# A change to a kernel

A Trainium2 kernel in Tile. Each change is traced through the code before it is run; then its result is given, and at the end why.

## The inputs

The reference program's inputs, by name, type and shape:

~~~text
x: float32 [3125, 256]
src: int32 [53125]
dst: int32 [53125]
edge_attr_3: float32 [53125, 3]
edge_type_8: int32 [53125]
L0_gnn_Wl1: float32 [256, 256]
L0_gnn_Wr1: float32 [256, 256]
L0_gnn_att1: float32 [4, 64]
L0_gnn_b1: float32 [256]
L0_gnn_Wl2: float32 [256, 256]
L0_gnn_Wr2: float32 [256, 256]
L0_gnn_att2: float32 [1, 256]
L0_gnn_b2: float32 [256]
L0_ffn_W_fx: float32 [256, 512]
L0_ffn_b_fx: float32 [512]
L0_ffn_W_x: float32 [256, 512]
L0_ffn_b_x: float32 [512]
L0_ffn_W_slice: float32 [64, 64]
L0_ffn_b_slice: float32 [64]
L0_ffn_W_q: float32 [64, 64]
L0_ffn_W_k: float32 [64, 64]
L0_ffn_W_v: float32 [64, 64]
L0_ffn_W_out: float32 [512, 256]
L0_ffn_b_out: float32 [256]
L0_ffn_temperature: float32 [1, 8, 1, 1]
L1_gnn_weight: float32 [8, 256, 256]
L1_gnn_h_bias: float32 [256]
L1_gnn_loop_weight: float32 [256, 256]
L1_ffn_W_gat: float32 [256, 16]
L1_ffn_att_src: float32 [4, 4]
L1_ffn_att_dst: float32 [4, 4]
L1_ffn_b_gat: float32 [16]
L1_ffn_ln_gamma: float32 [16]
L1_ffn_ln_beta: float32 [16]
L1_ffn_W1: float32 [4, 256, 512]
L1_ffn_b1: float32 [4, 512]
L1_ffn_W2: float32 [4, 512, 256]
L1_ffn_b2: float32 [4, 256]
L1_ffn_edge_index: int32 [2, 65536]
L2_gnn_W1: float32 [256, 256]
L2_gnn_b1: float32 [256]
L2_gnn_W2: float32 [256, 256]
L2_gnn_b2: float32 [256]
L2_ffn_router_w: float32 [32, 256]
L2_ffn_router_b: float32 [32]
L2_ffn_W1: float32 [32, 256, 64]
L2_ffn_b1: float32 [32, 64]
L2_ffn_W2: float32 [32, 64, 256]
L2_ffn_b2: float32 [32, 256]
L3_gnn_W: float32 [256, 256]
L3_gnn_a_src: float32 [8, 32]
L3_gnn_a_dst: float32 [8, 32]
L3_gnn_edge_W: float32 [256, 3]
L3_gnn_edge_b: float32 [256]
L3_gnn_bias: float32 [256]
L3_ffn_Wg: float32 [256, 8]
L3_ffn_bg: float32 [8]
L3_ffn_W1: float32 [8, 256, 1024]
L3_ffn_b1: float32 [8, 1024]
L3_ffn_W2: float32 [8, 1024, 256]
L3_ffn_b2: float32 [8, 256]
~~~

## The kernel

This version passes the check below. Parts that the changes do not touch are left out, as marked.

~~~python
import math
from contextlib import ExitStack
from types import SimpleNamespace
import concourse.bass as bass
import concourse.tile as tile
from concourse import mybir
from concourse._compat import with_exitstack
from concourse.masks import make_identity
F32 = mybir.dt.float32
BF16 = mybir.dt.bfloat16
I32 = mybir.dt.int32
AF = mybir.ActivationFunctionType
ALU = mybir.AluOpType
AX = mybir.AxisListType
PSUM = bass.MemoryType.PSUM
DRAM = bass.MemoryType.DRAM
P = 128
D = 256
KD = D // P
N = 3125
NT = (N + P - 1) // P
NP = NT * P
LAST = N - (NT - 1) * P
BIG = 1.0e30
# ... lines 25 to 32 left out
def parts(tc, a, k, X, XNT):
    nc = tc.nc
    dram, ident, ident_b, lane, ones = k.dram, k.ident, k.ident_b, k.lane, k.ones
# ... lines 36 to 57 left out
        with tc.tile_pool(name="tp", bufs=4, space=PSUM) as tp:
# ... lines 59 to 66 left out
    def layernorm(into=None):
        with tc.tile_pool(name="ln", bufs=1) as lp:
            xn = into if into is not None else lp.tile([P, NT, D], F32, name="xn")
            st = lp.tile([P, NT, 6], F32, name="ln_st")
            mv = lp.tile([P, NT, 2], F32, name="ln_mv")
# ... lines 72 to 81 left out
    def node_matmul(ps, t, w, cols):
        for k in range(KD):
            nc.tensor.matmul(ps, XNT[:, k, t * P : (t + 1) * P], w[:, k, cols],
                             start=(k == 0), stop=(k == KD - 1))
    def edge_places(name, keep, sp, sw, pp, src, dst, parts, extra):
        n_edges = dst.shape[0]
        J = n_edges // parts
# ... lines 89 to 100 left out
        t_i = sp.tile([parts, J], I32, name="t_i")
        nc.vector.tensor_single_scalar(t_i, d_i, P - 1, op=ALU.bitwise_and)
        nc.vector.tensor_copy(rec[:, :, 1], t_i)
        nc.vector.tensor_single_scalar(t_i, d_i, 7, op=ALU.logical_shift_right)
# ... lines 105 to 107 left out
        nc.vector.tensor_scalar(past, d_i, float(N), None, op0=ALU.is_ge)
# ... lines 109 to 114 left out
        for b in range(NT):
            eq = sw.tile([parts, J], F32, name="eq")
            nc.vector.tensor_scalar(eq, w_f, float(b), None, op0=ALU.is_equal)
            nc.vector.tensor_reduce(cnt[:, b : b + 1], eq, AX.X, ALU.add)
        before = sp.tile([P, P], F32, name="before")
# ... lines 120 to 137 left out
        nc.vector.tensor_scalar(pos, w_f, float(NT), DROPPED, op0=ALU.is_ge, op1=ALU.mult)
        for b in range(NT):
            eq = sw.tile([parts, J], F32, name="eq")
# ... lines 141 to 148 left out
        nc.gpsimd.iota(tile_no, pattern=[[1, TW]], base=0, channel_multiplier=0,
                       allow_small_or_imprecise_dtypes=True)
# ... lines 151 to 173 left out
    def sort_edges(name, keep, src, dst, parts, extra):
        T = n_edge_tiles(dst.shape[0])
        with tc.tile_pool(name=name + "_k", bufs=1) as kp:
            with tc.tile_pool(name=name + "_p", bufs=1) as sp, tc.tile_pool(name=name + "_w", bufs=2) as sw, \
# ... lines 178 to 182 left out
    def route_places(pool):
        src, dst = a["L1_ffn_edge_index"][0], a["L1_ffn_edge_index"][1]
        with tc.tile_pool(name="route_p", bufs=1) as sp, tc.tile_pool(name="route_w", bufs=2) as sw, \
# ... lines 186 to 200 left out
        for engine, ins in zip(engines, behind):
# ... lines 202 to 208 left out
    def gather(pool, table, width, idx, name="g"):
# ... lines 210 to 219 left out
    def softmax_edges(T, rec, win, table, width, H, C1, dst_feat, dst_w, logits, M, O, psum,
# ... lines 221 to 223 left out
        with tc.tile_pool(name="eg", bufs=LAG * STEPS + 2) as eg, \
                tc.tile_pool(name="ew", bufs=LAG * STEPS) as ew:
# ... lines 226 to 228 left out
            def steps(t):
# ... lines 230 to 234 left out
                pen = ew.tile([P, P], BF16, name="pen")
# ... lines 236 to 281 left out
                if H == 1:
                    last = nc.vector.scalar_tensor_tensor(ob, ob, ex[:, 1:2], ag, op0=ALU.mult, op1=ALU.add)
                else:
                    nc.vector.tensor_mul(ob, ob, spread(ex[:, H:], [P, H, C1]))
                    last = nc.vector.tensor_add(ob, ob, ag)
# ... lines 287 to 292 left out
    def sum_edges(T, rec, win, table, idx_word, acc, width, count=False):
        with tc.tile_pool(name="sg", bufs=6) as sg, tc.tile_pool(name="sw", bufs=3) as sw, \
# ... lines 295 to 309 left out
    def first_of(pool, s, best, iota_e, E, name):
        oh = pool.tile([P, NT, E], F32, name=name)
        at = pool.tile([P, NT], F32, name=name + "_at")
# ... lines 313 to 317 left out
    def places(pool, E):
        iota_e = pool.tile([P, NT, E], F32, name="iota_e")
        nc.gpsimd.iota(iota_e, pattern=[[0, NT], [1, E]], base=0, channel_multiplier=0,
                       allow_small_or_imprecise_dtypes=True)
# ... lines 322 to 344 left out
        with tc.tile_pool(name="rt", bufs=2, space=PSUM) as rp:
# ... lines 346 to 351 left out
    def moe(E, F, gates, w1, b1, w2, b2):
        FC = F // P
        with tc.tile_pool(name="mw", bufs=2) as mw, tc.tile_pool(name="mc", bufs=1) as mc:
# ... lines 355 to 359 left out
            with tc.tile_pool(name="mps", bufs=3, space=PSUM) as mps, tc.tile_pool(name="mh", bufs=2) as mh:
# ... lines 361 to 364 left out
                for e in range(E):
# ... lines 366 to 369 left out
                    for c, n in CHUNKS:
                        ht = mh.tile([P, FC, 512], F32, name="ht")
# ... lines 372 to 385 left out
    def gatv2(wl, wr, att, H, rec, win, T, O):
        C = D // H
        table = dram.tile([NP, H * (C + 1)], F32, name=f"gat{H}")
        with tc.tile_pool(name="gp", bufs=1) as gp:
# ... lines 390 to 400 left out
            with tc.tile_pool(name="gw", bufs=2) as gw, tc.tile_pool(name="gps", bufs=2, space=PSUM) as gps:
# ... lines 402 to 420 left out
    def layer_gatv2(rec, win, T):
        layernorm()
        with tc.tile_pool(name="l0", bufs=1) as lp, tc.tile_pool(name="l0w", bufs=2) as lw:
# ... lines 424 to 440 left out
        with tc.tile_pool(name="l0", bufs=1) as lp, tc.tile_pool(name="l0w", bufs=2) as lw:
# ... lines 442 to 450 left out
    def layer_slices():
        H, C, INNER = 8, 64, 512
        PR = H // 2
        with tc.tile_pool(name="sc", bufs=1) as sc, tc.tile_pool(name="sk", bufs=2) as sk:
# ... lines 455 to 478 left out
            with tc.tile_pool(name="tkp", bufs=1, space=PSUM) as tkp, \
                    tc.tile_pool(name="slp", bufs=1, space=PSUM) as slp:
                tk = [tkp.tile([P, P + 1], F32, name=f"tk{c}") for c in range(PR)]
                for c0, n in CHUNKS:
# ... lines 483 to 489 left out
                    for i in range(n // P):
# ... lines 491 to 512 left out
                        rows = P if t < NT - 1 else LAST
# ... lines 514 to 522 left out
            at = sc.tile([P, PR, C], F32, name="at")
            vs = sc.tile([P, PR, P], F32, name="vs")
            with tc.tile_pool(name="atp", bufs=1, space=PSUM) as atp:
                for c in range(PR):
# ... lines 527 to 536 left out
                    for w, nm in ((wq, "qt"), (wk, "kt")):
                        ps = atp.tile([P, P], F32, name="a_ps", bufs=2)
                        nc.tensor.matmul(ps, w, tbt, start=True, stop=True)
                        s_ = sk.tile([P, P], F32, name=nm)
# ... lines 541 to 586 left out
    def layer_rgcn(rec, win, T, deg):
        R = 8
        layernorm()
        table = dram.tile([R * NP, D], F32, name="rel")
        with tc.tile_pool(name="rc", bufs=1) as rc, tc.tile_pool(name="rw", bufs=2) as rw:
# ... lines 592 to 597 left out
            acc = rc.tile([P, NT, D + 1], F32, name="acc")
# ... lines 599 to 621 left out
    def gat_gates(gc, O, hg, tmp, rows):
        H, C = 4, 4
        HC = H * C
        S = [P, NT, HC]
# ... lines 626 to 648 left out
    def layer_gat_moe(rec, win, T):
        H, C = 4, 4
        HC = H * C
        WID = H * (C + 1) + H
        layernorm()
        table = dram.tile([NP, WID], F32, name="gmoe")
        with tc.tile_pool(name="gc", bufs=1) as gc:
            wg = kxn(a["L1_ffn_W_gat"], HC, gc, "wg")
            rows = {k: row(a["L1_ffn_" + k], HC, gc, k)
# ... lines 658 to 691 left out
    def layer_gcn(rec, win, T, deg):
        with tc.tile_pool(name="nc_", bufs=1) as cp, tc.tile_pool(name="ncw", bufs=2) as cw:
            XN = cp.tile([P, NT, D], F32, name="XN")
            layernorm(XN)
            dinv = root(cp, deg, [P, NT], 1e-6, "dinv")
            acc = cp.tile([P, NT, D], F32, name="acc")
            def conv(i):
                table = dram.tile([NP, D], F32, name=f"gcn{i}")
# ... lines 700 to 728 left out
    def layer_switch():
        E, H = 32, 64
        PR = E // 2
        with tc.tile_pool(name="wc", bufs=1) as wc:
# ... lines 733 to 742 left out
            rw = kxn(a["L2_ffn_router_w"], E, wc, "rws")
# ... lines 744 to 756 left out
            pen = wc.tile([E, NP], F32, name="pens")
            nc.vector.tensor_scalar(pen, pt, -1.0, BIG, op0=ALU.add, op1=ALU.mult)
            with tc.tile_pool(name="wps", bufs=3, space=PSUM) as wps, tc.tile_pool(name="wh", bufs=2) as wh:
                for c, n in CHUNKS:
                    ht = wh.tile([P, PR, 512], F32, name="hts")
# ... lines 762 to 777 left out
    def layer_gat_attr(rec, win, T):
        H, C = 8, 32
        WID = H * (C + 1) + H
        layernorm()
        table = dram.tile([NP, WID], F32, name="gattr")
        with tc.tile_pool(name="ac", bufs=1) as ac:
# ... lines 784 to 795 left out
            with tc.tile_pool(name="aw", bufs=3) as aw, tc.tile_pool(name="aps", bufs=2, space=PSUM) as aps:
# ... lines 797 to 837 left out
    def layer_moe():
        E = 8
        with tc.tile_pool(name="fc", bufs=1) as fc:
# ... lines 841 to 851 left out
def general(tc, a, out, k):
    nc = tc.nc
    with tc.tile_pool(name="gconst", bufs=1) as const:
        X = const.tile([P, NT, D], F32, name="X")
        XNT = const.tile([P, KD, NP], F32, name="XNT")
# ... lines 857 to 860 left out
        def main_extra(sp, rec, rec_i, s_i, J):
# ... lines 862 to 866 left out
            at = sp.tile([parts, J, 3], F32, name="attr")
# ... lines 868 to 876 left out
        with tc.tile_pool(name="rtp", bufs=1) as rtp:
# ... lines 878 to 886 left out
E = 53125
EP = 125
EJ = E // EP
RW = 6
C4 = 4
def profile():
# ... lines 893 to 897 left out
    for g in range(NT):
        d = 1
        while True:
            tail = max(1.0 - sum(p[:d]), 0.0)
# ... lines 902 to 907 left out
KS = profile()
OFF = [sum(KS[:g]) for g in range(NT)]
TOT = sum(KS)
DC = KS[0] + 3
BATCH = 5
# ... lines 913 to 919 left out
def scatter(tc, group, table, idx, in_, **bounds):
    s = tc.nc.gpsimd.indirect_dma_start(out=table, out_offset=index(idx), in_=in_, in_offset=None, **bounds)
    tc.declare_no_dep(s.ins, group=group, reason="each node has a row of its own")
    tc.add_to_no_dep_group(group, s.ins)
def pipeline(tc, seq, bufs, lead, fetch, steps, tail):
    at = SimpleNamespace(fetched=0, step=0, live=0, tails=[])
    n = len(seq)
    def turn():
        for _ in range(2):
# ... lines 929 to 961 left out
def norm_stats(nc, f, pool, xs, name):
    n = len(xs)
    st = pool.tile([P, n, 6], F32, name=name + "_st")
    mv = pool.tile([P, n, 2], F32, name=name + "_mv")
    for i, x in enumerate(xs):
        nc.vector.bn_stats(st[:, i, :], x)
        nc.vector.bn_aggr(mv[:, i, :], st[:, i, :])
    var = pool.tile([P, n], F32, name=name + "_var")
    nc.vector.tensor_scalar_add(var, mv[:, :, 1], 1e-5)
    return mv, f.root(pool, var, [P, n], 1e-12, name)
def prologue(tc, a, k):
    nc, dram, ident, ones = tc.nc, k.dram, k.ident, k.ones
# ... lines 974 to 978 left out
    with tc.tile_pool(name="pr", bufs=1) as pr, tc.tile_pool(name="prw", bufs=3) as prw, \
# ... lines 980 to 985 left out
        X = pr.tile([P, NT, D], F32, name="X0")
# ... lines 987 to 990 left out
        nc.gpsimd.iota(n_f, pattern=[[P, NT]], base=0, channel_multiplier=1,
                       allow_small_or_imprecise_dtypes=True)
        cls_f = pr.tile([P, DC], F32, name="cls_f")
        nc.gpsimd.iota(cls_f, pattern=[[1, DC]], base=0, channel_multiplier=0,
                       allow_small_or_imprecise_dtypes=True)
        before = pr.tile([P, P], F32, name="before")
# ... lines 997 to 1012 left out
        S = pr.tile([P, NT + 1], F32, name="S")
        nc.vector.memset(S[:, NT:], float(E))
        for b in range(0, NT, BATCH):
            less = prw.tile([P, BATCH, EJ], F32, name="less", bufs=2)
            for i in range(BATCH):
                t = b + i
                rows = prw.tile([P, EJ], I32, name="rows", bufs=6)
# ... lines 1020 to 1023 left out
        up = pr.tile([P, P], F32, name="up")
# ... lines 1025 to 1033 left out
        nc.vector.tensor_scalar(real, n_f, float(N), None, op0=ALU.is_lt)
# ... lines 1035 to 1075 left out
        for g in range(NT - 1, -1, -1):
            nc.vector.memset(least[:, KS[g] + 1 : KS[g] + 2], float(NP - P * g))
        over = pr.tile([P, DC], F32, name="over")
# ... lines 1079 to 1082 left out
        fall = pr.tile([EP, EJ - 1], F32, name="fall")
        nc.vector.tensor_tensor(fall, d_i[:, 1:], d_i[:, :-1], ALU.is_lt)
        nc.vector.tensor_reduce(bad[:EP, 1:2], fall, AX.X, ALU.add)
# ... lines 1086 to 1093 left out
        rec_i = rec.bitcast(I32)
        s_i = pr.tile([EP, EJ], I32, name="s_i")
        nc.sync.dma_start(s_i, a["src"].rearrange("(p j) -> p j", j=EJ))
        ty = pr.tile([EP, EJ], I32, name="ty")
        nc.sync.dma_start(ty, a["edge_type_8"].rearrange("(p j) -> p j", j=EJ))
        at = pr.tile([EP, EJ, 3], F32, name="attr")
        nc.sync.dma_start(at, a["edge_attr_3"].rearrange("(p j) w -> p j w", j=EJ))
# ... lines 1101 to 1107 left out
        nc.scalar.copy(rec[:, :, 2:5], at)
# ... lines 1109 to 1112 left out
        for s, n in enumerate(("Wl1", "Wr1")):
            nc.sync.dma_start(wlr[:, s, :, :D], a["L0_gnn_" + n].rearrange("(k p) n -> p k n", p=P))
            with_scores(nc, pr, wlr[:, s], att, 4, f"ws{s}")
        mv, r = norm_stats(nc, f, pr, [X[:, t, :] for t in range(NT)], "ln0")
        for t in range(NT):
            xn = prw.tile([P, D], F32, name="xn0")
            nc.vector.tensor_scalar(xn, X[:, t, :], mv[:, t, 0:1], r[:, t : t + 1],
                                    op0=ALU.subtract, op1=ALU.mult)
            ps = prq.tile([P, KD, P], F32, name="tp0")
            for c in range(KD):
                nc.tensor.transpose(ps[:, c, :], xn[:, c * P : (c + 1) * P], ident)
            xt = prw.tile([P, KD, P], F32, name="xt0")
            nc.scalar.copy(xt, ps)
            rr = prw.tile([P, RR], F32, name="rr0")
            for s in range(2):
# ... lines 1128 to 1130 left out
                nc.scalar.copy(rr[:, s * W4 : (s + 1) * W4], ps)
            nc.gpsimd.tensor_copy(rr[:, 2 * W4 :], X[:, t, :])
            nc.sync.dma_start(k.R1[t * P : (t + 1) * P, :], rr)
            nc.sync.dma_start(k.T1[t * P : (t + 1) * P, :], rr[:, :W4])
        f.route_places(pr)
@with_exitstack
def quick(ctx: ExitStack, tc: tile.TileContext, a: dict, out: bass.AP, k):
    nc, dram, ident, ones = tc.nc, k.dram, k.ident, k.ones
    q = ctx.enter_context(tc.tile_pool(name="q", bufs=1))
    X = q.tile([P, NT, D], F32, name="X")
    XNT = q.tile([P, KD, NP], F32, name="XNT")
    f = parts(tc, a, k, X, XNT)
    PR = q.tile([P, NT, 4], F32, name="PR")
    nc.sync.dma_start(PR, k.perm_d.rearrange("(t p) w -> p t w", p=P))
    PRi = PR.bitcast(I32)
# ... lines 1146 to 1153 stand in the diff
    zeros = q.tile([P, D], F32, name="zeros")
    nc.vector.memset(zeros, 0.0)
    zero = zeros[0:1, :]
    def pid(g):
        return PRi[:, g, 0:1]
    def table_of(name, width, rows=NP + 1):
        t = dram.tile([rows, width], F32, name=name)
        nc.sync.dma_start(t[NP : NP + 1, :], zero[:, :width])
        return t
    def batches():
        return [range(b, b + BATCH) for b in range(0, NT, BATCH)]
    def to_columns(pool, psum, x, into):
        ps = psum.tile([P, KD, P], F32, name="tps", bufs=2)
        for c in range(KD):
            nc.tensor.transpose(ps[:, c, :], x[:, c * P : (c + 1) * P], ident)
        nc.scalar.copy(into, ps)
    def norm_pieces(pool, psum, gs, into=None):
        mv, r = norm_stats(nc, f, pool, [X[:, g, :] for g in gs], "ln")
        yield 0
        for i, g in enumerate(gs):
            xn = into[:, g, :] if into is not None else pool.tile([P, D], F32, name="xn")
            nc.vector.tensor_scalar(xn, X[:, g, :], mv[:, i, 0:1], r[:, i : i + 1],
                                    op0=ALU.subtract, op1=ALU.mult)
            to_columns(pool, psum, xn, XNT[:, :, g * P : (g + 1) * P])
            yield 0
    def normed(pool, psum, gs, into=None):
        for _ in norm_pieces(pool, psum, gs, into):
            pass
    def token_tables(name, choices, n_exp, rows):
        T = (choices * NP + n_exp * (rows - 1)) // rows
        tin, tout = (dram.tile([T * rows, D], F32, name=f"{name}_{s}") for s in ("in", "out"))
        nc.scalar.dma_start(tin.rearrange("(r p) d -> p r d", p=P),
                            zeros[:, None, :].to_broadcast([P, T * rows // P, D]))
        return T, tin, tout
    def expert_places(pool, psum, ohs, n_exp, rows, T, pos_i):
        M = NT * len(ohs)
        S = [P, n_exp, M]
        oh = pool.tile(S, F32, name="pl_oh")
        for i, o in enumerate(ohs):
# ... lines 1193 to 1196 left out
        before = pool.tile([P, P], F32, name="pl_before")
        nc.gpsimd.affine_select(out=before, in_=ones, pattern=[[1, P]], compare_op=ALU.is_gt,
                                fill=0.0, base=0, channel_multiplier=-1)
# ... lines 1200 to 1207 left out
        n_i = pool.tile([P, n_exp], I32, name="pl_ni")
        nc.vector.tensor_scalar_add(n_i, cps[:, 0, :], float(rows - 1))
        nc.vector.tensor_single_scalar(n_i, n_i, rows.bit_length() - 1, op=ALU.logical_shift_right)
# ... lines 1211 to 1214 left out
        base = pool.tile([P, n_exp], F32, name="pl_base")
        nc.vector.tensor_sub(base, ends, n_f)
        nc.vector.tensor_scalar(base, base, float(rows), -1.0, op0=ALU.mult, op1=ALU.add)
        nc.vector.tensor_add(base, base, cps[:, 1, :])
        nc.vector.tensor_add(pre, pre, base[:, :, None].to_broadcast(S))
# ... lines 1220 to 1225 left out
        nc.gpsimd.iota(tile_no, pattern=[[1, TW]], base=0, channel_multiplier=0,
                       allow_small_or_imprecise_dtypes=True)
# ... lines 1228 to 1245 left out
    def chunks(g, own=0):
        n = KS[g] + own
        return [(c, min(C4, n - c)) for c in range(0, n, C4)]
    def all_chunks(own=0):
        return [(g, c, n, c + n == KS[g] + own) for g in range(NT) for c, n in chunks(g, own)]
    def weigh(pool, psum, g, L, H, tiles, own=0):
        K = KS[g] + own
# ... lines 1253 to 1259 left out
        nc.vector.tensor_sub(L, L, mx[:, None, :].to_broadcast([P, K, H]))
        nc.scalar.activation(L, L, AF.Exp)
        yield 0
        den = pool.tile([P, H], F32, name="den")
        nc.vector.tensor_reduce(den, by_head, AX.X, ALU.add)
        acc = psum.tile([P, D], F32, name="acc", bufs=2)
        done = 0
        for (c, n), t in zip(chunks(g, own), tiles):
# ... lines 1268 to 1271 left out
            else:
                nc.vector.tensor_mul(wv[:, :n, :].rearrange("p s (h c) -> p s h c", h=H),
                                     t[:, :n, :D].rearrange("p s (h c) -> p s h c", h=H),
                                     L[:, c : c + n, :, None].to_broadcast([P, n, H, D // H]))
            for s in range(n):
                nc.tensor.matmul(acc, ident, wv[:, s, :], start=(c + s == 0), stop=(c + s == K - 1))
            done += 1
            if done == 2:
                yield done
                done = 0
        weighed[g] = acc, den
        yield done
    weighed = {}
    def gat(H, table, own_rows, att, gp, mp, sp, psum, opened, finish):
        W = D + H
        st = {}
        def fetch(g, c, n, last):
# ... lines 1289 to 1292 left out
            t = st[g].tiles[c] = gp.tile([P, C4, W], F32, name="gt")
            for s in range(n - last):
                gather(nc, t[:, s, :], table, recs_i[:, OFF[g] + c + s, 0:1])
        def own(g, c, n, last):
            if c == 0:
                opened(g)
                st[g].L = sp.tile([P, KS[g] + 1, H], F32, name="L", bufs=4)
            if last:
                nc.scalar.copy(st[g].tiles[c][:, n - 1, :], st[g].R[:, 0, :])
        def add(g, c, n, last):
            m = st[g].m = mp.tile([P, C4, W], F32, name="m")
            nc.vector.tensor_add(m[:, :n, :], st[g].tiles[c][:, :n, :], st[g].R[:, 1:2, :].to_broadcast([P, n, W]))
            nc.scalar.activation(m[:, :n, :D], m[:, :n, :D], AF.Abs)
            ms[g, c] = m
        def score(g, c, n, last):
            m, L = ms.pop((g, c)), st[g].L[:, c : c + n, :]
            nc.vector.tensor_mul(m[:, :n, :D], m[:, :n, :D], att[:, None, :].to_broadcast([P, n, D]))
# ... lines 1310 to 1312 left out
        def tail(g):
            yield from weigh(sp, psum, g, st[g].L, H, list(st[g].tiles.values()), own=1)
            st.pop(g)
            yield from finish(g, *weighed.pop(g))
        pipeline(tc, all_chunks(1), gbufs, 8, fetch, (own, add, score), tail)
    def plain_sum(table, idx, gp, psum, start, tail):
        accs, tiles = {}, {}
        def fetch(g, c, n, last):
            t = tiles[g, c] = gp.tile([P, C4, D], F32, name="gt")
            for s in range(n):
                gather(nc, t[:, s, :], table, idx[:, OFF[g] + c + s : OFF[g] + c + s + 1])
        def add(g, c, n, last):
            if c == 0:
                accs[g] = psum.tile([P, D], F32, name="acc", bufs=2)
                start(accs[g], g)
            t = tiles.pop((g, c))
            for s in range(n):
# ... lines 1330 to 1335 stand in the diff
    with tc.tile_pool(name="gg", bufs=gbufs) as gp, tc.tile_pool(name="gm", bufs=3) as mp, \
            tc.tile_pool(name="gs", bufs=3) as sp, tc.tile_pool(name="gw", bufs=1) as wp, \
            tc.tile_pool(name="gps", bufs=1, space=PSUM) as psum:
        att1 = f.row(a["L0_gnn_att1"], D, wp, "att1")
        att2 = f.row(a["L0_gnn_att2"], D, wp, "att2")
        b1 = f.row(a["L0_gnn_b1"], D, wp, "b1")
        b2 = f.row(a["L0_gnn_b2"], D, wp, "b2")
        wlr = wp.tile([P, 2, KD, W1], F32, name="wlr2")
        for s, n in enumerate(("Wl2", "Wr2")):
            nc.sync.dma_start(wlr[:, s, :, :D], a["L0_gnn_" + n].rearrange("(k p) n -> p k n", p=P))
            with_scores(nc, wp, wlr[:, s], att2, 1, "ws")
        for r in (att1, att2):
            nc.vector.tensor_scalar(r, r, 0.4, None, op0=ALU.mult)
        def own_rows1(g):
            o, K = OFF[g], KS[g]
            gather(nc, recs[:, o : o + K, :].rearrange("p k w -> p (k w)"), k.rec_d, PRi[:, g, 1:2])
            R = sp.tile([P, RR], F32, name="R", bufs=5)
            gather(nc, R, k.R1, pid(g))
            nc.vector.tensor_scalar(pen[:, o : o + K], slot[:, :K], PR[:, g, 2:3], -BIG,
# ... lines 1355 to 1358 left out
        def opened1(g):
            nc.scalar.copy(X[:, g, :], xs.pop(g))
        def finish1(g, acc, den):
            nc.vector.reciprocal(den, den)
            h = sp.tile([P, D], F32, name="h")
            nc.vector.tensor_mul(h.rearrange("p (h c) -> p h c", h=4), acc.rearrange("p (h c) -> p h c", h=4),
                                 den[:, :, None].to_broadcast([P, 4, 64]))
# ... lines 1366 to 1369 left out
            yield 0
            nc.vector.tensor_scalar(h, h, 0.0, -1.0, op0=ALU.max, op1=ALU.add)
            nc.vector.tensor_add(h, h, e)
            ht = sp.tile([P, KD, P], F32, name="ht")
            to_columns(sp, psum, h, ht)
            yield 0
            r2 = sp.tile([P, 2, W1], F32, name="r2", bufs=4)
            for s in range(2):
                ps = psum.tile([P, W1], F32, name="lr", bufs=2)
                for c in range(KD):
                    nc.tensor.matmul(ps, ht[:, c, :], wlr[:, s, c, :], start=(c == 0), stop=(c == KD - 1))
                nc.scalar.copy(r2[:, s, :], ps)
            nc.sync.dma_start(R2[g], r2)
            yield 0
# ... lines 1384 to 1396 stand in the diff
            return R
        def finish2(g, acc, den):
            nc.vector.reciprocal(den, den)
            nc.vector.scalar_tensor_tensor(X[:, g, :], acc, den, X[:, g, :], op0=ALU.mult, op1=ALU.add)
            nc.vector.tensor_add(X[:, g, :], X[:, g, :], b2)
# ... lines 1402 to 1409 stand in the diff
            nc.sync.dma_start(rel[8 * NP + r : 8 * NP + r + 1, :], zero)
        H, C, INNER = 8, 64, 512
        PP = H // 2
        with tc.tile_pool(name="sc", bufs=1) as sc:
            wfx = f.kxn(a["L0_ffn_W_fx"], INNER, sc, "wfx")
            wx = f.kxn(a["L0_ffn_W_x"], INNER, sc, "wx")
            bfx = f.row(a["L0_ffn_b_fx"], INNER, sc, "bfx")
            bx = sc.tile([P, PP], F32, name="bx")
            nc.sync.dma_start(bx, a["L0_ffn_b_x"].rearrange("(c p) -> p c", p=P))
            bsl = f.row(a["L0_ffn_b_slice"], C, sc, "bsl")
            rtemp = f.row(a["L0_ffn_temperature"], H, sc, "rtemp")
            nc.vector.tensor_scalar(rtemp, rtemp, 0.1, 5.0, op0=ALU.max, op1=ALU.min)
# ... lines 1422 to 1431 left out
            wsl, wq, wk, wv_ = (twice(a["L0_ffn_W_" + n], "w" + n) for n in ("slice", "q", "k", "v"))
            SW = sc.tile([P, NT, INNER], F32, name="SW")
            tok = sc.tile([P, PP, P + 1], F32, name="tok")
            with tc.tile_pool(name="tkp", bufs=1, space=PSUM) as tkp, tc.tile_pool(name="sk", bufs=2) as sk:
                tk = [tkp.tile([P, 2, P + 1], F32, name=f"tk{c}") for c in range(2)]
                for c0, n in CHUNKS:
                    xmt = sk.tile([P, PP, 512], F32, name="xmt")
                    for c in range(PP):
                        ps = tkp.tile([P, 512], F32, name="xm_ps", bufs=2)
                        for kk in range(KD):
                            nc.tensor.matmul(ps[:, :n], wx[:, kk, c * P : (c + 1) * P], XNT[:, kk, c0 : c0 + n],
                                             start=(kk == 0), stop=(kk == KD - 1))
                        nc.scalar.activation(xmt[:, c, :n], ps[:, :n], AF.Identity, bias=bx[:, c : c + 1])
                    for i in range(n // P):
# ... lines 1446 to 1451 left out
                        nc.vector.tensor_add(sw, lps, bsl[:, None, :].to_broadcast([P, H, C]))
# ... lines 1453 to 1458 left out
                        f.node_matmul(fps, t, wfx, slice(0, INNER))
# ... lines 1460 to 1467 left out
                        rows = P if t < NT - 1 else LAST
                        for c in range(PP):
                            nc.tensor.matmul(tk[c // 2][:, c % 2, :], SW[:rows, t, c * P : (c + 1) * P],
                                             fx[:rows, c, :], start=(t == 0 and c % 2 == 0), stop=(t == NT - 1),
                                             skip_group_check=True)
# ... lines 1473 to 1478 left out
            at = sc.tile([P, PP, C], F32, name="at")
            halves = [slice(s * C, (s + 1) * C) for s in range(2)]
            with tc.tile_pool(name="atp", bufs=1, space=PSUM) as atp, tc.tile_pool(name="sb", bufs=1) as sb:
# ... lines 1482 to 1506 left out
                nc.scalar.copy(vs, ps)
# ... lines 1508 to 1510 left out
                for r in halves:
                    nc.vector.tensor_scalar(at[r, :, :], ps[r, :, r], C ** -0.5, None, op0=ALU.mult)
                mx = sc.tile([P, PP], F32, name="amx")
                nc.vector.tensor_reduce(mx, at, AX.X, ALU.max)
                nc.vector.tensor_sub(at, at, f.spread(mx, [P, PP, C]))
                nc.scalar.activation(at, at, AF.Exp)
                nc.vector.tensor_reduce(mx, at, AX.X, ALU.add)
                nc.vector.reciprocal(mx, mx)
                nc.vector.tensor_mul(at, at, f.spread(mx, [P, PP, C]))
                for r in halves:
                    nc.vector.tensor_copy(tb[r, :, r], at[r, :, :])
# ... lines 1522 to 1526 left out
                nc.scalar.copy(ot, ps)
                for c in range(0, PP, 2):
# ... lines 1529 to 1531 left out
                    nc.scalar.copy(PW[:, c : c + 2, :], ps)
            with tc.tile_pool(name="sop", bufs=2, space=PSUM) as sop, tc.tile_pool(name="sk", bufs=2) as sk:
# ... lines 1534 to 1537 left out
                def given(t):
                    ps = sop.tile([P, PP, P], F32, name="swt_ps")
                    for c in range(PP):
                        nc.tensor.transpose(ps[:, c, :], SW[:, t, c * P : (c + 1) * P], ident)
                    swt = sk.tile([P, PP, P], F32, name="swt")
                    nc.scalar.copy(swt, ps)
# ... lines 1544 to 1548 left out
                def rel_rows(g):
                    hx = sk.tile([P, 8 * D], F32, name="hx")
                    for r in range(0, 8, 2):
                        ps = sop.tile([P, 2 * D], F32, name="hx_ps")
                        f.node_matmul(ps, g, w, slice(r * D, (r + 2) * D))
                        if r % 4:
                            nc.scalar.copy(hx[:, r * D : (r + 2) * D], ps)
                        else:
                            nc.vector.tensor_copy(hx[:, r * D : (r + 2) * D], ps)
                    scatter(tc, "rel", rel_n, pid(g), hx)
                for gs in batches():
                    for t in gs:
                        given(t)
                    normed(sk, sop, gs)
                    for g in gs:
                        rel_rows(g)
        H, C = 4, 4
        HC = H * C
        GW = 32
        gm = dram.tile([NP, GW], F32, name="gm")
        with tc.tile_pool(name="rg", bufs=12) as gp, tc.tile_pool(name="rs", bufs=2) as sp, \
                tc.tile_pool(name="rc", bufs=1) as wp, tc.tile_pool(name="rcp", bufs=1, space=PSUM) as psum:
            wl = f.kxn(a["L1_gnn_loop_weight"], D, wp, "w_loop")
            hb = f.row(a["L1_gnn_h_bias"], D, wp, "h_bias")
            wg = f.kxn(a["L1_ffn_W_gat"], HC, wp, "wg")
            at_r = wp.tile([P, 2, HC], F32, name="at_r")
# ... lines 1575 to 1580 stand in the diff
            def tail(g, acc):
                nc.vector.scalar_tensor_tensor(X[:, g, :], acc, 0.5 ** 0.5, X[:, g, :], op0=ALU.mult, op1=ALU.add)
                nc.vector.tensor_add(X[:, g, :], X[:, g, :], hb)
                if g % BATCH < BATCH - 1:
                    return
                yield 0
                gs = range(g - BATCH + 1, g + 1)
                yield from norm_pieces(sp, psum, gs)
                tbs = []
                for g_ in gs:
                    ps = psum.tile([P, HC], F32, name="hg_ps", bufs=2)
                    f.node_matmul(ps, g_, wg, slice(0, HC))
                    tb = sp.tile([P, GW], F32, name="tb", bufs=2 * BATCH)
                    tv = tb[:, : H * (C + 1)].rearrange("p (h c) -> p h c", h=H)
                    nc.vector.memset(tb, 1.0)
                    nc.scalar.copy(tv[:, :, :C], ps.rearrange("p (h c) -> p h c", h=H))
                    m = sp.tile([P, 2, HC], F32, name="m2")
                    nc.vector.tensor_mul(m, ps[:, None, :].to_broadcast([P, 2, HC]), at_r)
                    nc.vector.tensor_reduce(tb[:, H * (C + 1) : H * (C + 3)],
                                            m.rearrange("p s (h c) -> p (s h) c", h=H), AX.X, ALU.add)
                    tbs.append(tb)
                    yield 0
                yield 0
                yield 0
                for g_, tb in zip(gs, tbs):
                    scatter(tc, "gm", gm, pid(g_), tb)
                    yield 0
            plain_sum(rel, relz, gp, psum, loop, tail)
        routes = f.route_tiles(rt_pool)
        with tc.tile_pool(name="gc", bufs=1) as gc:
            rows = {n: f.row(a["L1_ffn_" + n], HC, gc, n) for n in ("b_gat", "ln_gamma", "ln_beta")}
# ... lines 1612 to 1620 left out
            def logits(pool, t, g, pm):
                l = pool.tile([P, H], F32, name="l")
                nc.vector.tensor_add(l, g[:, H * (C + 1) : H * (C + 2)], pm)
                f.leaky(l, l)
                return l
            with tc.tile_pool(name="gpe", bufs=1, space=PSUM) as gpe:
                rec, win, T = routes
                f.softmax_edges(T, rec, win, gm, GW, H, C + 1, AD, H, logits, M, O, gpe)
            hg = gc.tile([P, NT, HC], F32, name="hg")
            tmp = gc.tile([P, NT, HC], F32, name="tmp")
            gates_n = f.gat_gates(gc, O, hg, tmp, rows)
            gd = dram.tile([NP, C], F32, name="gd")
            nc.sync.dma_start(gd.rearrange("(t p) w -> p t w", p=P), gates_n)
# ... lines 1634 to 1639 stand in the diff
    XN = XNH[:, :, :D]
    SWE, SWH = 32, 64
    lgs = xnp.tile([P, NT, SWE], F32, name="lgs")
    sw_pos = xnp.tile([P, NT], I32, name="sw_pos")
    sw_T, sw_in, sw_out = token_tables("sw", 1, SWE, P)
    rs = dram.tile([SWE, SWH + 1, D + 1], F32, name="rs")
    nc.sync.dma_start(rs[:, :SWH, :D], a["L2_ffn_W2"])
# ... lines 1647 to 1653 stand in the diff
        own = wp.tile([P, NT, D], F32, name="own")
        ws = [f.kxn(a[f"L2_gnn_W{i}"], D, wp, f"w{i}") for i in (1, 2)]
        b1 = f.row(a["L2_gnn_b1"], D, wp, "b1")
        b2 = f.row(a["L2_gnn_b2"], D, wp, "b2")
# ... lines 1658 to 1671 stand in the diff
                to_table(0, g, XNT[:, :, g * P : (g + 1) * P])
                scatter(tc, "gcn0", tables[0], pid(g), own[:, g, :])
        def tail1(g, acc):
            i = g % BATCH
            if i == 0:
                st.hs, st.ss = [], sp.tile([P, BATCH], F32, name="ss")
            h = sp.tile([P, D], F32, name="h", bufs=2 * BATCH)
            nc.vector.scalar_tensor_tensor(h, acc, dinv[:, g : g + 1], b1, op0=ALU.mult, op1=ALU.add)
            sq = sp.tile([P, D], F32, name="sq")
            nc.vector.tensor_mul(sq, h, h)
            nc.vector.tensor_reduce(st.ss[:, i : i + 1], sq, AX.X, ALU.add)
            st.hs.append(h)
            if i < BATCH - 1:
                return
            hs, gs = st.hs, range(g - BATCH + 1, g + 1)
            r = f.root(sp, st.ss, [P, BATCH], 1e-12, "nrm")
            yield 0
            for i, g_ in enumerate(gs):
                nc.vector.tensor_scalar(hs[i], hs[i], r[:, i : i + 1], None, op0=ALU.mult)
                ht = sp.tile([P, KD, P], F32, name="ht")
                to_columns(sp, psum, hs[i], ht)
                yield 0
                to_table(1, g_, ht)
            for _ in range(3):
                yield 0
            for g_ in gs:
# ... lines 1698 to 1704 stand in the diff
            nc.vector.scalar_tensor_tensor(X[:, g, :], acc, dinv[:, g : g + 1], X[:, g, :],
                                           op0=ALU.mult, op1=ALU.add)
# ... lines 1707 to 1719 stand in the diff
        nc.vector.tensor_reduce(best, lgs, AX.X, ALU.max)
        pick = f.first_of(wc, lgs, best, f.places(wc, SWE), SWE, "picks")
        win = expert_places(wc, wps, [pick], SWE, P, sw_T, sw_pos)
        for g in range(NT):
            scatter(tc, "sw_in", sw_in, sw_pos[:, g : g + 1], XN[:, g, :])
        hts = [wc.tile([SWH + 1, P], F32, name=f"hts{i}") for i in range(3)]
        for h in hts:
            nc.vector.memset(h[SWH : SWH + 1, :], 1.0)
        FOUR = 4
        ld, xt, ht, ys = {}, {}, {}, {}
        regs = {}
        def load(j):
            if j % WG == 0:
                regs["e"] = experts_at(win, j, SWE)
# ... lines 1734 to 1744 left out
        def turn_rows(j):
            xt[j] = wx.tile([P, KD, P], F32, name="xt")
            ps = wps.tile([P, KD, P], F32, name="wt_ps")
            for c in range(KD):
                nc.tensor.transpose(ps[:, c, :], ld[j][0][:, c * P : (c + 1) * P], ident)
            nc.scalar.copy(xt[j], ps)
        def hidden(j):
# ... lines 1752 to 1755 left out
            ht[j] = hts[j % 3]
            nc.scalar.activation(ht[j][:SWH, :], ps, AF.Relu, bias=ld[j][2][:SWH, D:])
        def given_back(j):
# ... lines 1759 to 1761 left out
            nc.tensor.matmul(ps, ht.pop(j), ld.pop(j)[2][:, :D], start=True, stop=True)
# ... lines 1763 to 1770 left out
    TA = dram.tile([NP, WA], F32, name="TA")
    E3, F3, R3 = 8, 1024, 2 * P
    FC3 = F3 // P
    T3, top_in, top_out = token_tables("top", 2, E3, R3)
    lg3 = xnp.tile([P, NT, E3], F32, name="lg3")
    b1t = dram.tile([E3, P, FC3], F32, name="b1t")
# ... lines 1777 to 1780 left out
    with tc.tile_pool(name="ag", bufs=abufs) as gp, tc.tile_pool(name="am", bufs=2) as mp, \
            tc.tile_pool(name="as", bufs=2) as sp, tc.tile_pool(name="aw", bufs=1) as wp, \
            tc.tile_pool(name="aps", bufs=1, space=PSUM) as psum:
        w = wp.tile([P, KD, D + 2 * H], F32, name="w3")
        nc.sync.dma_start(w[:, :, :D], a["L3_gnn_W"].rearrange("(k p) n -> p k n", p=P))
        bias = f.row(a["L3_gnn_bias"], D, wp, "bias3")
        wg = f.kxn(a["L3_ffn_Wg"], E3, wp, "wg3")
        bg = f.row(a["L3_ffn_bg"], E3, wp, "bg3")
# ... lines 1789 to 1800 left out
        for gs in batches():
# ... lines 1802 to 1852 left out
        def tail(g):
            L = Ls.pop(g)
            nc.vector.tensor_add(L, L, HD[:, g : g + 1, D:].to_broadcast([P, KS[g], H]))
            f.leaky(L, L)
            yield from weigh(sp, psum, g, L, H, tiles.pop(g))
            acc, den = weighed.pop(g)
            nc.vector.tensor_scalar_max(den, den, 1e-10)
            nc.vector.reciprocal(den, den)
            h = sp.tile([P, D], F32, name="h")
            nc.vector.tensor_mul(h.rearrange("p (h c) -> p h c", h=H), acc.rearrange("p (h c) -> p h c", h=H),
                                 den[:, :, None].to_broadcast([P, H, C]))
            nc.vector.tensor_add(X[:, g, :], X[:, g, :], bias)
            nc.vector.tensor_add(X[:, g, :], X[:, g, :], h)
            if g % BATCH == BATCH - 1:
                gs = range(g - BATCH + 1, g + 1)
                yield 0
                yield from norm_pieces(sp, psum, gs, XN)
                for g_ in gs:
                    ps = psum.tile([P, 2, D], F32, name="e_ps", bufs=3)[:, 0, :E3]
                    f.node_matmul(ps, g_, wg, slice(0, E3))
                    nc.vector.tensor_add(lg3[:, g_, :], ps, bg)
                    yield 0
        pipeline(tc, all_chunks(), abufs, 8, fetch, (attrs, enc, score), tail)
    with tc.tile_pool(name="fc", bufs=1) as fc, tc.tile_pool(name="fw", bufs=2) as fw, \
            tc.tile_pool(name="fx", bufs=2) as fx, tc.tile_pool(name="fps", bufs=2, space=PSUM) as fps:
# ... lines 1878 to 1897 left out
        ld, xt, ht = {}, {}, {}
# ... lines 1899 to 1921 left out
        def hidden3(j):
            ht[j] = fx.tile([P, FC3, R3], F32, name="ht")
# ... lines 1924 to 1931 left out
        def given_back3(j):
            _, _, _, w2, b2 = ld.pop(j)
# ... lines 1934 to 1951 left out
def tile_network(ctx: ExitStack, tc: tile.TileContext, a: dict, out: bass.AP):
    nc = tc.nc
    const = ctx.enter_context(tc.tile_pool(name="const", bufs=1))
    k = SimpleNamespace(dram=ctx.enter_context(tc.tile_pool(name="dram", bufs=1, space=DRAM)))
    k.ident = const.tile([P, P], F32, name="ident")
# ... lines 1957 to 1960 left out
    nc.gpsimd.iota(k.lane, pattern=[[1, P]], base=0, channel_multiplier=0,
                   allow_small_or_imprecise_dtypes=True)
# ... lines 1963 to 2001 left out
~~~

## The check

Each version is built for the chip and then run in the instruction-level simulator with its race detector on. The run must end, and the outputs must be finite and agree with the reference within bounds. A version can fail by a data race, a semaphore race, a deadlock, NaN or inf, wrong values, a read of memory that it has not written, or a refusal by the build. The simulator fills memory that was never written with NaN and refuses most reads of bytes that still belong to an earlier tile. Tile gives a tile its slot at its first write; tiles of one tag take their slots in the order in which the code first writes them, while other ready work may be reordered; a deadlock over slots is found when the kernel is built.

## Change 1, to the kernel above

~~~diff
--- before.py
+++ after.py
@@ -1146,8 +1146,8 @@
     recs = q.tile([P, TOT, RW], F32, name="recs")
     recs_i = recs.bitcast(I32)
     pen = q.tile([P, TOT], F32, name="pen")
-    srcz = q.tile([P, TOT], I32, name="srcz")
     relz = q.tile([P, TOT], I32, name="relz")
+    live = q.tile([P, TOT], F32, name="live")
     slot = q.tile([P, KS[0]], F32, name="slot")
     nc.gpsimd.iota(slot, pattern=[[1, KS[0]]], base=0, channel_multiplier=0,
                    allow_small_or_imprecise_dtypes=True)
@@ -1330,6 +1330,40 @@
                 nc.tensor.matmul(accs[g], ident, t[:, s, :], start=False, stop=(last and s == n - 1))
             return 1
         pipeline(tc, all_chunks(), 12, 8, fetch, (add,), lambda g: tail(g, accs.pop(g)))
+    adj = dram.tile([NT, P, NT * P], BF16, name="adj")
+    def adj_clear():
+        n = NT * P // 8
+        for i in range(8):
+            nc.sync.dma_start(adj.rearrange("g p c -> p g c")[:, :, i * n : (i + 1) * n],
+                              zeros.bitcast(BF16)[:, None, :n].to_broadcast([P, NT, n]))
+    def adj_places(pool, adj_f, adj_at, adj_n):
+        src = recs_i[:, :, 0]
+        t_i = pool.tile([P, TOT], I32, name="aj_i")
+        at = pool.tile([P, TOT], F32, name="aj_f")
+        nc.vector.tensor_single_scalar(t_i, src, P - 1, op=ALU.bitwise_and)
+        nc.vector.tensor_scalar(at, t_i, float(NT * P), None, op0=ALU.mult)
+        nc.vector.tensor_single_scalar(t_i, src, 7, op=ALU.logical_shift_right)
+        nc.vector.scalar_tensor_tensor(at, t_i, float(P), at, op0=ALU.mult, op1=ALU.add)
+        j_f = pool.tile([P, 1], F32, name="aj_j")
+        nc.gpsimd.iota(j_f, pattern=[[0, 1]], base=0, channel_multiplier=1, allow_small_or_imprecise_dtypes=True)
+        for g in range(NT):
+            o, K = OFF[g], KS[g]
+            nc.vector.tensor_scalar(at[:, o : o + K], at[:, o : o + K], j_f, float(g * P * NT * P),
+                                    op0=ALU.add, op1=ALU.add)
+            eq = pool.tile([P, KS[0], KS[0]], F32, name="aj_eq", bufs=2)[:, :K, :K]
+            s_ = src[:, o : o + K]
+            nc.vector.tensor_tensor(eq, s_[:, :, None].to_broadcast([P, K, K]),
+                                    s_[:, None, :].to_broadcast([P, K, K]), ALU.is_equal)
+            nc.vector.tensor_mul(eq, eq, live[:, None, o : o + K].to_broadcast([P, K, K]))
+            nc.vector.tensor_reduce(adj_f[:, o : o + K], eq, AX.X, ALU.add)
+        nc.vector.tensor_copy(adj_n, adj_f)
+        nc.vector.scalar_tensor_tensor(at, pen, -16.0e6 / BIG, at, op0=ALU.mult, op1=ALU.max)
+        nc.vector.tensor_copy(adj_at, at)
+    def adj_fill(adj_at, adj_n):
+        rows = adj.rearrange("g p (c o) -> (g p c) o", o=1)
+        for i in range(TOT):
+            scatter(tc, "adj", rows, adj_at[:, i : i + 1], adj_n[:, i : i + 1],
+                    bounds_check=NT * P * NT * P - 1, oob_is_err=False)
     T2 = dram.tile([NP, W1], F32, name="T2")
     R2 = dram.tile([NT, P, 2 * W1], F32, name="R2")
     gbufs = 15
@@ -1384,13 +1418,11 @@
             yield 0
             scatter(tc, "T2", T2, pid(g), r2[:, 0, :])
         gat(4, k.T1, own_rows1, att1, gp, mp, sp, psum, opened1, finish1)
-        live = wp.tile([P, TOT], F32, name="live")
         nc.vector.tensor_scalar(live, pen, 1.0 / BIG, 1.0, op0=ALU.mult, op1=ALU.add)
-        for into, w, last in ((srcz, 0, NP), (relz, 1, 8 * NP)):
-            z = wp.tile([P, TOT], F32, name="z")
-            nc.vector.tensor_scalar(z, recs_i[:, :, w], float(-last), None, op0=ALU.add)
-            nc.vector.tensor_mul(z, z, live)
-            nc.vector.tensor_scalar(into, z, float(last), None, op0=ALU.add)
+        z = wp.tile([P, TOT], F32, name="z")
+        nc.vector.tensor_scalar(z, recs_i[:, :, 1], float(-8 * NP), None, op0=ALU.add)
+        nc.vector.tensor_mul(z, z, live)
+        nc.vector.tensor_scalar(relz, z, float(8 * NP), None, op0=ALU.add)
         def own_rows2(g):
             R = sp.tile([P, 2, W1], F32, name="R", bufs=5)
             nc.sync.dma_start(R, R2[g])
@@ -1402,8 +1434,11 @@
             if g % BATCH == BATCH - 1:
                 yield 0
                 yield from norm_pieces(sp, psum, range(g - BATCH + 1, g + 1))
+        adj_clear()
         gat(1, T2, own_rows2, att2, gp, mp, sp, psum, lambda g: None, finish2)
     with tc.tile_pool(name="rt", bufs=1) as rt_pool:
+        adj_at = rt_pool.tile([P, TOT], I32, name="adj_at")
+        adj_n = rt_pool.tile([P, TOT], BF16, name="adj_n")
         rel = dram.tile([8 * (NP + 1), D], F32, name="rel")
         rel_n = rel.rearrange("(n r) d -> n (r d)", r=8)
         for r in range(8):
@@ -1575,6 +1610,7 @@
             for i, n in enumerate(("att_src", "att_dst")):
                 ap = a["L1_ffn_" + n]
                 nc.sync.dma_start(at_r[:, i, :], bass.AP(tensor=ap.tensor, offset=ap.offset, ap=[[0, P], [1, HC]]))
+            adj_places(wp, wp.tile([P, TOT], F32, name="adj_f"), adj_at, adj_n)
             def loop(acc, g):
                 for c in range(KD):
                     nc.tensor.matmul(acc, XNT[:, c, g * P : (g + 1) * P], wl[:, c, :], start=(c == 0), stop=False)
@@ -1634,6 +1670,7 @@
             gates = gc.tile([P, NT, C], F32, name="gates")
             for g in range(NT):
                 gather(nc, gates[:, g, :], gd, pid(g))
+            adj_fill(adj_at, adj_n)
             f.moe(4, 512, gates, a["L1_ffn_W1"], a["L1_ffn_b1"], a["L1_ffn_W2"], a["L1_ffn_b2"])
     xnp = ctx.enter_context(tc.tile_pool(name="xnp", bufs=1))
     XNH = xnp.tile([P, NT, D + 8], F32, name="XN")
@@ -1647,7 +1684,7 @@
     nc.sync.dma_start(rs[:, SWH, :D], a["L2_ffn_b2"])
     nc.sync.dma_start(rs[:, :SWH, D], a["L2_ffn_b1"])
     nc.sync.dma_start(rs[:, SWH, D], zero[0:1, :SWE])
-    with tc.tile_pool(name="ng", bufs=12) as gp, tc.tile_pool(name="ns", bufs=3) as sp, \
+    with tc.tile_pool(name="ng", bufs=3) as gp, tc.tile_pool(name="ns", bufs=3) as sp, \
             tc.tile_pool(name="nw", bufs=1) as wp, tc.tile_pool(name="nps", bufs=1, space=PSUM) as psum:
         rw = f.kxn(a["L2_ffn_router_w"], SWE, wp, "rws")
         rb = f.row(a["L2_ffn_router_b"], SWE, wp, "rbs")
@@ -1658,14 +1695,45 @@
         deg = wp.tile([P, NT], F32, name="deg")
         nc.vector.tensor_scalar_add(deg, PR[:, :, 2], 1.0)
         dinv = f.root(wp, deg, [P, NT], 1e-6, "dinv")
-        tables = [table_of(f"gcn{i}", D) for i in (1, 2)]
+        tables = [dram.tile([NP, D], F32, name=f"gcn{i}") for i in (1, 2)]
+        F12 = XNT.rearrange("p k n -> p (k n)").bitcast(BF16).rearrange("p (b s d) -> p b s d", s=2, d=D)
+        F3_ = wp.tile([P, NT, D], BF16, name="F3")
+        def edge_sum(table, tail):
+            for gs in batches():
+                b = slice(gs[0], gs[-1] + 1)
+                F = sp.tile([P, BATCH, D], F32, name="F", bufs=2)
+                nc.sync.dma_start(F, table[gs[0] * P : (gs[-1] + 1) * P, :].rearrange("(t p) d -> p t d", p=P))
+                for i in range(2):
+                    nc.scalar.copy(F12[:, b, i, :], F)
+                    nc.vector.tensor_sub(F if i == 0 else F3_[:, b, :], F, F12[:, b, i, :])
+            tails = []
+            for g in range(NT):
+                A = gp.tile([P, NT, P], BF16, name="adj_g")
+                nc.sync.dma_start(A.rearrange("p b j -> p (b j)"), adj[g])
+                acc = psum.tile([P, 2, D], F32, name="acc", bufs=2)
+                for b in range(NT):
+                    nc.tensor.matmul(acc.rearrange("p s d -> p (s d)"), A[:, b, :],
+                                     F12[:, b, :, :].rearrange("p s d -> p (s d)"),
+                                     start=(b == 0), stop=False, skip_group_check=True)
+                    nc.tensor.matmul(acc[:, 0, :], A[:, b, :], F3_[:, b, :], start=False, stop=(b == NT - 1),
+                                     skip_group_check=True)
+                for t in list(tails):
+                    if next(t, None) is None:
+                        tails.remove(t)
+                s_ = sp.tile([P, D], F32, name="sum")
+                nc.vector.tensor_add(s_, acc[:, 0, :], own[:, g, :])
+                nc.vector.tensor_add(s_, s_, acc[:, 1, :])
+                t = tail(g, s_)
+                if t:
+                    tails.append(t)
+            for t in tails:
+                for _ in t:
+                    pass
         def to_table(i, g, cols):
             ps = psum.tile([P, D], F32, name="c_ps", bufs=2)
             for c in range(KD):
                 nc.tensor.matmul(ps, cols[:, c, :], ws[i][:, c, :], start=(c == 0), stop=(c == KD - 1))
             nc.scalar.activation(own[:, g, :], ps, AF.Copy, scale=dinv[:, g : g + 1])
-        def start(acc, g):
-            nc.tensor.matmul(acc, ident, own[:, g, :], start=True, stop=False)
         for gs in batches():
             normed(sp, psum, gs, XN)
             for g in gs:
@@ -1698,7 +1766,7 @@
                 scatter(tc, "gcn1", tables[1], pid(g_), own[:, g_, :])
                 yield 0
         st = SimpleNamespace()
-        plain_sum(tables[0], srcz, gp, psum, start, tail1)
+        edge_sum(tables[0], tail1)
         def tail2(g, acc):
             nc.vector.tensor_add(X[:, g, :], X[:, g, :], b2)
             nc.vector.tensor_add(X[:, g, :], X[:, g, :], XN[:, g, :])
@@ -1707,13 +1775,19 @@
             if g % BATCH == BATCH - 1:
                 gs = range(g - BATCH + 1, g + 1)
                 yield 0
-                yield from norm_pieces(sp, psum, gs, XN)
-                for g_ in gs:
+                mv, r = norm_stats(nc, f, sp, [X[:, g_, :] for g_ in gs], "ln")
+                for i, g_ in enumerate(gs):
+                    nc.vector.tensor_scalar(XN[:, g_, :], X[:, g_, :], mv[:, i, 0:1], r[:, i : i + 1],
+                                            op0=ALU.subtract, op1=ALU.mult)
+                    ht = sp.tile([P, KD, P], F32, name="ht")
+                    to_columns(sp, psum, XN[:, g_, :], ht)
                     ps = psum.tile([P, D], F32, name="c_ps", bufs=2)
-                    f.node_matmul(ps[:, :SWE], g_, rw, slice(0, SWE))
+                    for c in range(KD):
+                        nc.tensor.matmul(ps[:, :SWE], ht[:, c, :], rw[:, c, :], start=(c == 0), stop=(c == KD - 1))
                     nc.vector.tensor_add(lgs[:, g_, :], ps[:, :SWE], rb)
-                    yield 0
-        plain_sum(tables[1], srcz, gp, psum, start, tail2)
+                    if i % 2:
+                        yield 0
+        edge_sum(tables[1], tail2)
     with tc.tile_pool(name="wc", bufs=1) as wc, tc.tile_pool(name="ww", bufs=6) as ww, \
             tc.tile_pool(name="wx", bufs=3) as wx, tc.tile_pool(name="wps", bufs=2, space=PSUM) as wps:
         best = wc.tile([P, NT], F32, name="bests")
~~~

### Trace

1. Hunks in order.
- 1146: `srcz` goes; `live` moves to pool `q`.
- 1330: DRAM `adj` [25,128,3200] BF16; new `adj_clear`, `adj_places` (tags `aj_i`, `aj_f`, `aj_j`, `aj_eq`), `adj_fill` (group "adj").
- 1384: only `relz` is built; `live` is written into the `q` tile.
- 1402: `adj_clear()` is called; `adj_at` I32 and `adj_n` BF16 enter `rt_pool`.
- 1575: `adj_places` is called in pool `rc`, with `adj_f`.
- 1634: `adj_fill` is called before `f.moe`.
- 1647: pool `ng` goes from 12 to 3 bufs.
- 1658: `tables` lose the zero row; `F12` aliases `XNT`; new `F3`, `F`, `adj_g`, `sum`; PSUM `acc` becomes [P,2,D]; `start` goes.
- 1698: `edge_sum(tables[0], tail1)`.
- 1707: `tail2` transposes into `ht` instead of `XNT`; `edge_sum(tables[1], tail2)`.

2. `adj_clear`. n = 3200/8 = 400. `zeros` as BF16 has 512 columns, so `[:, None, :400]` fits. Trips 0 to 7 cover columns 0..399 up to 2800..3199, for all g and p. Dim 0 is the partition and the broadcast sits on the source. Each DMA has 3200 runs of 800 bytes over 16 engines, 200 each. Every byte of `adj` is written before `adj_fill`.

3. `live`, `relz`. `live` is written after the first `gat`, once `pen` is filled, and read in `adj_places` later. Pool `q` spans both. The `relz` arithmetic equals the old trip w=1. `srcz` had only the two removed `plain_sum` readers among the printed lines.

4. Index arithmetic. at = (src & 127)·3200 + (src >> 7)·128 + j + g·409600. That is element [g, src%128, (src>>7)·128 + j]. For src = 3124, g = 24, j = 127: 52·3200 + 24·128 + 127 + 9830400 = 9999999. The bound is 25·128·3200 − 1 = 10239999, below 2^24 = 16777216, so fp32 holds every value exactly. `t_i` and `src` are both I32 for the bitwise steps, the same form as `tensor_single_scalar(t_i, d_i, P - 1, ...)`. All operands are SBUF from partition 0.

5. Dead slots. `pen` is 0 or −BIG, as `live = pen/BIG + 1` implies. `pen · (−16e6/BIG)` gives 16e6, and `max` lifts `at` to 16e6, above the bound, with `oob_is_err=False`. Does a dead slot hold a larger or non-finite value? `src` is read as I32, which converts to a finite number; the largest form is 406400 + (src>>7)·128 + 9830527. The old code read the same word arithmetically. What dead records contain is decided in lines left out. A real neighbour's record stays under 16e6.

6. Duplicates. `eq` compares slots of one node, is masked by `live` on the last axis, and is summed: each live slot gets its edge multiplicity. Small integers are exact in BF16. The slice `[:, :K, :K]` is written in full before its two reads.

7. `adj_fill`. Within one DMA the indices that pass the bounds check differ in j, so they are unique, as the Trainium skill, "DMA: Bandwidth & Descriptors", demands. Two slots of one node with the same source write the same element from two DMAs. `declare_no_dep` removes that edge and both write the same count, so the value is safe. Does the group also drop the order against `adj_clear` and the `adj[g]` loads? Those are plain `dma_start` calls never added to the group, so they keep their dependencies. Whether the detector reports two declared writes that coincide, the Trainium skill does not say.

8. Node order. `A[:, b, :]` is lhsT with partition = src%128 and column j, so out[j] = Σ A[p, j]·F[p]. `F` block b holds table rows b·128+p. The tables are scattered by `pid(g)` and were formerly gathered by record word 0, so the rows are indexed by src. The output j is the permuted place, matching `own[:, g, :]`.

9. Are all 3200 table rows written? The new load `table[gs[0]*P : (gs[-1]+1)*P]` reads rows 0..639 on the first trip and 2560..3199 on the last, where the old gathers touched only sources below N. A NaN row times zero would give NaN. There are 25·128 = 3200 scatters into a [NP, D] table, with no bounds arguments. The declared reason is "each node has a row of its own", and the prologue's `n_f` counts all 3200 ids, with `real` marking padding. So `pid` is a permutation of 0..3199 and every row is written; the permutation itself is built in lines left out. The passing code also loads all of `gm` and `gd` by node tile through `pid`. Padding rows must be finite: they pass through layernorm with 1e-5 and `deg` + 1.

10. `F12`. `XNT` holds 2·3200·4 = 25600 bytes; 25·2·256·2 = 25600. The load of `F` follows all scatters, which follow the `to_table(0, ...)` reads of `XNT`. Split: hi = bf16(F); F −= hi; mid = bf16(F); `F3_` = F − mid. Three terms give about 24 bits. `tail1` uses `ht`; `tail2` now does too, so nothing overwrites `F12` mid-sum. The second `edge_sum` rewrites `F12` after the first sum's matmuls, tracked on the same tile. Later readers of `XNT` in lines 1789 to 1852 are left out; the printed `node_matmul` at L3 follows `norm_pieces`, which rewrites it.

11. PSUM accumulation. `acc` is 512 fp32, one bank. At b=0 the first matmul has `start=True` and writes all 512 columns, setting their bits. By the Trainium skill, "PSUM — Partial Sum Buffer", a later matmul without the flag adds where bits are set. So columns 0..255 collect hi plus third term, and 256..511 collect mid. Both operands are BF16. Banks: `acc` 2, `tps` 2, `c_ps` 2 = 6 of 8. Each `tensor_add` takes one PSUM input.

12. Does `tail1` overwrite `own` too early? For gs = 0..4, `to_table(1, g_)` runs at g = 6 onward, after `s_` read `own[:, 0..4]`. It has 1+5+3+5 = 14 yields, so three tails overlap; the scatter follows each write. `h` has 10 slots: batch 0 is consumed at g = 6..10; the eleventh `h` comes at g = 11, since each tail starts one trip late. `st.ss` is fed in order.

13. `sum` has 3 slots. `tail(g, s_)` first runs at g+1, before `s_` of g+1 is written, so two are live at most. `next(t, None)` sees 0, not None, on a yield. After g = 24 the remaining tails drain in list order. `tail2` is a generator with the same start.

14. Space. `ng` falls from 12·4096 = 49152 to 3·6400 = 19200 bytes. Added: `F3` 12800, `F` 10240, `sum` 3072, total 45312. This stage shrinks. In `rc`, three [P,TOT] tiles and two `aj_eq` slots are added, and `rt` gains 6·TOT bytes; `KS` comes from lines left out, so these totals cannot be formed.

15. No printed line yields a fault. The riskiest accesses are the full-table load, closed by `scatter(tc, "gcn0", tables[0], pid(g), own[:, g, :])` over all 25 groups, and the coinciding `adj` writes, closed by `declare_no_dep` with equal values. Space in `rc` and `rt` stays open. The forecast is a pass.

Verdict before the run: it passes the check (chance of passing: 62 in 100).

### Result

The version failed with a data race.

~~~text
RaceCondition: Single-core race (core 0)
WRITE(adj_1331) without proper synchronization with prior op WRITE(adj_1331) that updates DMASW6_49 to 4880, but this WRITE only waited on DMASW6_49 >= 4864. Both are SDMA packets (numbered per (queue, engine) ring, over the whole run, in the order their producers registered them): prior is packet #2046 on SWDGE queue 0 (qPoolDynamic) engine 10; current is packet #2049 on SWDGE queue 0 (qPoolDynamic) engine 10: same ring (engine 10), but no packet from #2046 up to (not including) #2049 carries DMB or WB, and a bit on the later packet itself orders nothing before it. Remedy: DMB or WB on the ea [cut]
Prior Instruction I-40321 :  PL DMACopy wait:S[DMASW6_49]>=4864 out=[dt.bfloat16@adj_1331_set:[[1, 10240000], [1, 1]]] in=[dt.bfloat16@adj_n_9533_set+5:[[453, 128], [1, 1]], dt.int32@adj_at_9532_set+5:[[453, 128], [1, 1]], R[Pool_val_10239999_40319]] queue=qPoolDynamic mode=Copy oob_is_err=False cce_op=AluOpType.bypass single_packet=False ant_dge_precooked=False  update:S[DMASW6_49]+=16
Current Instruction I-40330 :  PL DMACopy wait:S[DMASW1_49]>=4880 out=[dt.bfloat16@adj_1331_set:[[1, 10240000], [1, 1]]] in=[dt.bfloat16@adj_n_9533_set+8:[[453, 128], [1, 1]], dt.int32@adj_at_9532_set+8:[[453, 128], [1, 1]], R[Pool_val_10239999_40328]] queue=qPoolDynamic mode=Copy oob_is_err=False cce_op=AluOpType.bypass single_packet=False ant_dge_precooked=False  update:S[DMASW1_49]+=16
  Fi
~~~

## Trying a fix

Step 7 names the coincidence but calls it safe. I-40321 writes `adj` from column 5, I-40330 from column 8, waiting only for DMASW6_49 >= 4864, not 4880. Equal counts do not order writes. One slot per source must write; later duplicates need an index beyond 10239999.

~~~diff
--- before.py
+++ after.py
@@ -1347,4 +1347,6 @@
         j_f = pool.tile([P, 1], F32, name="aj_j")
         nc.gpsimd.iota(j_f, pattern=[[0, 1]], base=0, channel_multiplier=1, allow_small_or_imprecise_dtypes=True)
+        rank = pool.tile([P, KS[0]], F32, name="aj_rank")
+        nc.vector.tensor_scalar(rank, slot, -1.0, float(KS[0]), op0=ALU.mult, op1=ALU.add)
         for g in range(NT):
             o, K = OFF[g], KS[g]
@@ -1357,4 +1359,10 @@
             nc.vector.tensor_mul(eq, eq, live[:, None, o : o + K].to_broadcast([P, K, K]))
             nc.vector.tensor_reduce(adj_f[:, o : o + K], eq, AX.X, ALU.add)
+            nc.vector.tensor_mul(eq, eq, rank[:, None, :K].to_broadcast([P, K, K]))
+            dup = pool.tile([P, KS[0]], F32, name="aj_dup", bufs=2)[:, :K]
+            nc.vector.tensor_reduce(dup, eq, AX.X, ALU.max)
+            nc.vector.tensor_sub(dup, dup, rank[:, :K])
+            nc.vector.tensor_scalar(dup, dup, 0.0, 16.0e6, op0=ALU.is_gt, op1=ALU.mult)
+            nc.vector.tensor_tensor(at[:, o : o + K], at[:, o : o + K], dup, ALU.max)
         nc.vector.tensor_copy(adj_n, adj_f)
         nc.vector.scalar_tensor_tensor(at, pen, -16.0e6 / BIG, at, op0=ALU.mult, op1=ALU.max)
~~~

The earliest live slot has the largest `rank`, so its difference is 0 and it writes the full multiplicity; a later equal slot gets 16e6 and is dropped by the bounds check. Different places j or groups g never share an element. The patch adds three tiles of KS[0] words to `rc`, whose total rests on left-out lines. Faults later in the new `edge_sum` could still have been hidden. Chance of passing: 82 in 100.

The patched version passed the check.

The run confirms that dropping the repeated slots removes the reported race; the patched version was not run on a chip. The patch cures the overlap: one slot per node and source now writes, with the full multiplicity from `adj_f`, and the scatters stay unordered. It gives up no part of the change. The run also shows that the new tiles fit in `rc` and that no later fault in `edge_sum` was hidden.

## Why change 1 failed

The deciding rule is in the message: a shared ring orders no later write after an earlier one without a barrier bit. The Trainium skill, "DMA: Bandwidth & Descriptors", agrees. The older `scatter` calls through `pid` write distinct rows if `pid` is a permutation, as "each node has a row of its own" declares; the permutation is built in lines left out.

By the code, both writes carry the same count from `adj_n`, so either order leaves the same value and only the checker objects (chip not run).

The trace in hindsight. Step 7 reached the pair and released it: "`declare_no_dep` removes that edge and both write the same count, so the value is safe." Step 15 then called the writes closed "by `declare_no_dep` with equal values".

The unchecked assumption was that the declaration or equal data satisfies the detector. The declaration only removes the wait, and the check reports two unordered writes to the same memory as a race, whatever their values. The printed reason, "each node has a row of its own", is false for `adj`. The multiplicity sum over `eq` shows that repeated sources were expected, and no line dropped the repeated slots.

Smaller slips changed nothing. In step 12 the first `to_table(1, g_, ht)` runs at g = 7, not 6. In step 9 the 3200 rows of a table are written by 25 scatters of 128 rows, not by 3200 scatters. The printed lines there scatter `gm` and gather `gd` through `pid`; a load of all of `gm` is not among them, so that remark is unsupported. Step 9 also says that the old gathers touched only sources below N, but `srcz` sent dead slots to the zero row NP. The trace named no second fault, and the run of the patched version showed none.

To carry over. When a new caller reuses a scatter helper that declares its DMAs independent, check that the new indices that pass the bounds check are distinct across all DMAs of the group that nothing else orders, not only within one. Equal values at a shared address still leave two unordered writes, which this check reports as a race.
